# A change to a kernel

A Trainium2 kernel in Tile for eight cores. Each change is traced through the code before it is run; then its result is given, and at the end why.

## The inputs

From the reference program:

~~~python
kernel_name = 'mk_macaron_d1_jaxref_r8_677331'
~~~

The reference program's inputs, by name, type and shape, before any split over the cores:

~~~text
L0_attn_x: bfloat16 [4, 512, 256]
L0_attn_w_qkv: bfloat16 [768, 256]
L0_attn_b_qkv: bfloat16 [768]
L0_attn_w_out: bfloat16 [256, 256]
L0_attn_b_out: bfloat16 [256]
L0_ffn_Wr: bfloat16 [256, 12]
L0_ffn_br: bfloat16 [12]
L0_ffn_w1: bfloat16 [12, 256, 640]
L0_ffn_b1: bfloat16 [12, 640]
L0_ffn_w2: bfloat16 [12, 640, 256]
L0_ffn_b2: bfloat16 [12, 256]
L0_ffn_Wp1: bfloat16 [256, 128]
L0_ffn_bp1: bfloat16 [128]
L0_ffn_Wp2: bfloat16 [128, 1]
L0_ffn_bp2: bfloat16 [1]
~~~

## The kernel

This version passes the check below.

~~~python
import math
from contextlib import ExitStack
import ml_dtypes
import numpy as np
import concourse.bass as bass
import concourse.tile as tile
from concourse import mybir
from concourse.replica_groups import CoreAddress, get_dma_mask_from_physical, logical_to_physical_core_id
F32 = mybir.dt.float32
BF = mybir.dt.bfloat16
F16 = mybir.dt.float16
I32 = mybir.dt.int32
ACT = mybir.ActivationFunctionType
ALU = mybir.AluOpType
AX = mybir.AxisListType
ENG = mybir.EngineType
E, I, D, H = 12, 640, 256, 16
NI = I // 128
NB = 6
GROUPS = [list(range(8))]
def input_shard_spec():
    return {"L0_attn_x": (("core_a", "core_b"), "hbm", None)}
def _tables():
    bf = ml_dtypes.bfloat16
    start = 2.0 ** (-2.0 ** (-(math.log2(H) - 3)))
    slopes = np.array([start ** (i + 1) for i in range(H)], dtype=np.float32)
    lam = np.exp(-slopes.astype(np.float64))
    pos = np.arange(128)
    diff = pos[None, :] - pos[:, None]
    causal = np.where(diff >= 0, lam[:, None, None] ** np.maximum(diff, 0), 0.0)
    mask = np.zeros((128, 4, 4, 128))
    qdec = np.zeros((128, 2, 256))
    ldec = np.zeros((128, 2))
    for h in range(H):
        m, j, r = h // 8, (h % 8) // 2, h % 2
        mask[:, j, 2 * m + r, :] = causal[h]
        p0 = 16 * (h % 8)
        qdec[p0 : p0 + 16, m, :] = lam[h] ** (np.arange(256) + 1.0)[None, :]
        ldec[p0 : p0 + 16, m] = lam[h] ** 128
    kdec = lam[None, :] ** (127.0 - pos[:, None])
    diag = np.kron(np.eye(8), np.ones((16, 1)))
    par = np.stack([(pos // 16) % 2 == 0, (pos // 16) % 2 == 1], 1)
    return {
        "f32": np.concatenate([np.eye(128), kdec, ldec, diag, par], 1).astype(np.float32),
        "b16": np.concatenate([np.eye(128), diff > 0], 1).astype(bf),
        "mask": mask.reshape(128, 2048).astype(bf),
        "qdec": qdec.reshape(128, 512).astype(bf),
        "half": np.stack([np.full((128, 1), float(r % 2)) for r in range(8)]).astype(np.float32),
    }
def kernel(tc, ins, outs):
    nc = tc.nc
    out = outs[0]
    es = ExitStack()
    const = es.enter_context(tc.sbuf_pool(name="const", bufs=1))
    work = es.enter_context(tc.sbuf_pool(name="work", bufs=2))
    hpool = es.enter_context(tc.sbuf_pool(name="hp", bufs=3))
    psum = es.enter_context(tc.psum_pool(name="psum", bufs=1))
    banks = [psum.tile([128, 512], F32, name=f"bank{i}") for i in range(8)]
    turn = [0]
    def ps():
        turn[0] = (turn[0] + 1) % 8
        return banks[turn[0]]
    tabs = {k: nc.inline_tensor(v, name="tab_" + k) for k, v in _tables().items()}
    nc.scalar.preload_act_table_set("natural_log_exp_and_others")
    es.enter_context(tc.manual_schedule(engines={ENG.PE, ENG.Activation, ENG.DVE, ENG.SP}))
    xin = const.tile([128, 2, D], BF, name="xin")
    nc.sync.dma_start(out=xin[:], in_=ins["L0_attn_x"][0].rearrange("(t p) d -> p t d", p=128))
    tf = const.tile([128, 156], F32, name="tf")
    nc.sync.dma_start(out=tf[:], in_=tabs["f32"][:, :])
    ident, kdec, ldec, diag, par = tf[:, 0:128], tf[:, 128:144], tf[:, 144:146], tf[:, 146:154], tf[:, 154:156]
    tb = const.tile([128, 256], BF, name="tb")
    nc.scalar.dma_start(out=tb[:], in_=tabs["b16"][:, :])
    identb, tri = tb[:, 0:128], tb[:, 128:256]
    def count(n, dtype, name, pattern, base, step):
        t = const.tile([128, n], dtype, name=name)
        nc.gpsimd.iota(t[:], pattern, base=base, channel_multiplier=step, allow_small_or_imprecise_dtypes=True)
        return t
    iota = count(256, BF, "iota", [[1, 256]], 1, 0)[:]
    tok = count(2, BF, "tok", [[128, 2]], 1, 1)
    slot = count(NB, F32, "slot", [[128, NB]], 0, 1)[:]
    rows = count(768, F16, "rows", [[1, 768]], 0, 0)
    wr = const.tile([128, 2, E], BF, name="wr")
    nc.scalar.dma_start(out=wr[:], in_=ins["L0_ffn_Wr"][:, :].rearrange("(k p) e -> p k e", p=128))
    brt = const.tile([128, E], BF, name="brt")
    nc.gpsimd.dma_start(out=brt[:], in_=ins["L0_ffn_br"][:].partition_broadcast(128))
    bpad = const.tile([128, I + D], BF, name="bpad")
    nc.vector.memset(bpad[:], 0.0)
    nc.scalar.dma_start(out=bpad[0:E, 0:I], in_=ins["L0_ffn_b1"][:, :])
    nc.scalar.dma_start(out=bpad[0:E, I:], in_=ins["L0_ffn_b2"][:, :])
    brow = const.tile([128, 1024], BF, name="brow")
    esel = const.tile([128, E, 256], BF, name="esel")
    for e in range(E):
        nc.gpsimd.tensor_copy(esel[:, e, :], ident[:, e : e + 1].to_broadcast([128, 256]))
    nc.gpsimd.memset(brow[:], 0.0)
    w1, w2 = [], []
    for e in range(E):
        a = const.tile([128, 2, I], BF, name=f"w1_{e}")
        b = const.tile([128, NI, D], BF, name=f"w2_{e}")
        nc.sync.dma_start(out=a[:], in_=ins["L0_ffn_w1"][e].rearrange("(k p) i -> p k i", p=128))
        nc.sync.dma_start(out=b[:], in_=ins["L0_ffn_w2"][e].rearrange("(k p) d -> p k d", p=128))
        w1.append(a)
        w2.append(b)
    wp1 = const.tile([128, 2, 128], BF, name="wp1")
    nc.sync.dma_start(out=wp1[:], in_=ins["L0_ffn_Wp1"][:, :].rearrange("(k p) f -> p k f", p=128))
    pb = const.tile([128, 3], BF, name="pb")
    nc.sync.dma_start(out=pb[:, 0:1], in_=ins["L0_ffn_bp1"][:].rearrange("(p o) -> p o", o=1))
    nc.sync.dma_start(out=pb[:, 1:2], in_=ins["L0_ffn_Wp2"][:, :])
    nc.sync.dma_start(out=pb[:, 2:3], in_=ins["L0_ffn_bp2"][:].partition_broadcast(128))
    wqkv = const.tile([128, 6, D], BF, name="wqkv")
    nc.sync.dma_start(out=wqkv[:], in_=ins["L0_attn_w_qkv"][:, :].rearrange("(k p) d -> p k d", p=128))
    wo = const.tile([128, 2, D], BF, name="wo")
    nc.sync.dma_start(out=wo[:], in_=ins["L0_attn_w_out"][:, :].rearrange("(k p) d -> p k d", p=128))
    nc.sync.dma_start(out=brow[0:1, 0:768], in_=ins["L0_attn_b_qkv"][:].rearrange("(o f) -> o f", o=1))
    nc.sync.dma_start(out=brow[0:1, 768:1024], in_=ins["L0_attn_b_out"][:].rearrange("(o f) -> o f", o=1))
    qdec = const.tile([128, 2, 256], BF, name="qdec")
    nc.sync.dma_start(out=qdec[:], in_=tabs["qdec"][:, :].rearrange("p (a b) -> p a b", a=2))
    mask = const.tile([128, 4, 512], BF, name="mask")
    nc.sync.dma_start(out=mask[:], in_=tabs["mask"][:, :].rearrange("p (a b) -> p a b", a=4))
    pid = nc.gpsimd.partition_id()
    half = const.tile([128, 1], F32, name="half")
    nc.gpsimd.dma_start(out=half[:], in_=tabs["half"][bass.ds(pid, 1), :, :].rearrange("o p f -> p (o f)"))
    pidv = nc.vector.partition_id()
    base = (pidv // 2) * 2
    basep = (nc.tensor.partition_id() // 2) * 2
    got = [const.tile([128, 3 if n < 2 else 4, D], BF, name=f"got{n}") for n in range(4)]
    onesb = const.tile([128, 128], BF, name="onesb")
    nc.vector.memset(onesb[:], 1.0)
    epsb = const.tile([128, 1], F32, name="epsb")
    nc.vector.memset(epsb[:], 1e-5)
    for b in (4, 6, 7):
        nc.vector.memset(banks[b][:], 0.0)
    def xchg(dst, src):
        with tc.collective(replica_groups=GROUPS, shared_outs=[dst[:]], sems=1) as cc:
            inc = cc.remote_dma_broadcast_einops(dst[:], src, remote_sem=cc.sems[0], repeat="R p f -> S p R f")
            cc.wait_inc(cc.sems[0], inc, acquire=[dst[:]])
    def stats(xt, produce=None, second=None):
        st = work.tile([128, 2, 6], F32, name="lnst")
        mv = work.tile([128, 2, 2], F32, name="lnmv")
        for t in range(2):
            if produce:
                produce(t)
            nc.vector.bn_stats(st[:, t, :], xt[:, t, :])
        for t in range(2):
            nc.vector.bn_aggr(mv[:, t, :], st[:, t, :])
        rstd = work.tile([128, 2], F32, name="rstd")
        nc.scalar.activation(rstd[:], mv[:, :, 1], ACT.Ln, bias=epsb[:])
        nc.scalar.activation(rstd[:], rstd[:], ACT.Exp, scale=-0.5)
        if second:
            second()
        nm = work.tile([128, 2], F32, name="nm")
        nc.vector.scalar_tensor_tensor(nm[:], mv[:, :, 0], -1.0, rstd[:], ALU.mult, ALU.mult)
        return mv, rstd, nm
    def normalize(xt, mv, rstd, nm, split, name="xn"):
        xn = work.tile([128, 2, D], BF, name=name)
        for t in range(2):
            if split and t == 0:
                nc.vector.tensor_scalar(xn[:, t, :], xt[:, t, :], mv[:, t, 0:1], rstd[:, t : t + 1], ALU.subtract, ALU.mult)
            else:
                nc.scalar.activation(xn[:, t, :], xt[:, t, :], ACT.Identity, bias=nm[:, t : t + 1], scale=rstd[:, t : t + 1])
        return xn
    pw = ps()
    for k in range(2):
        nc.tensor.matmul(pw[:, 0:E], onesb[:], wr[:, k, :], start=k == 0, stop=k == 1)
    wsum = const.tile([128, E], F32, name="wsum")
    nc.vector.tensor_copy(wsum[:], pw[:, 0:E])
    def warm(n, bank):
        for _ in range(n):
            nc.tensor.matmul(banks[bank][:], onesb[:], esel[:, 0:2, :].rearrange("p a c -> p (a c)"), start=True, stop=True)
    def ffn(xt, exact, name, during, after, st):
        parts = [work.tile([128, 2, D], BF, name="xhi")]
        if not exact:
            parts.append(work.tile([128, 2, D], BF, name="xlo"))
        hs = []
        for t in range(2):
            bank = ps()
            pt = bank[:].bitcast(BF) if exact else bank[:]
            for k in range(2):
                nc.tensor.transpose(pt[:, k * 128 : k * 128 + 128], xt[:, t, k * 128 : k * 128 + 128], identb if exact else ident)
            src = pt[:, 0:256].rearrange("p (k c) -> p k c", k=2)
            nc.scalar.copy(parts[0][:, :, t * 128 : t * 128 + 128], src)
            hs.append(src)
        mv, rstd, nm = st()
        if exact:
            br = const.tile([128, E], F32, name="br")
            nc.vector.tensor_copy(br[:], brt[:])
            gp["br"] = br
        xn = normalize(xt, mv, rstd, nm, False)
        if not exact:
            for t in range(2):
                c = slice(t * 128, t * 128 + 128)
                nc.vector.tensor_tensor(parts[1][:, :, c], hs[t], parts[0][:, :, c], ALU.subtract)
        shift = work.tile([128, 2, E], F32, name="shift")
        for t in range(2):
            nc.vector.scalar_tensor_tensor(shift[:, t, :], wsum[:], nm[:, t : t + 1], gp["br"][:], ALU.mult, ALU.add)
        pl = ps()
        for t in range(2):
            n = 0
            for part in parts:
                for k in range(2):
                    nc.tensor.matmul(pl[:, t * E : t * E + E], part[:, k, t * 128 : t * 128 + 128], wr[:, k, :],
                                     start=n == 0, stop=n == 2 * len(parts) - 1)
                    n += 1
        warm(2, 7)
        lg = work.tile([128, 2, E], F32, name="lg")
        mx = work.tile([128, 2, 8], F32, name="mx")
        mk = work.tile([128, 2, E], BF, name="mk")
        for t in range(2):
            nc.vector.scalar_tensor_tensor(lg[:, t, :], pl[:, t * E : t * E + E], rstd[:, t : t + 1], shift[:, t, :], ALU.mult, ALU.add)
        for t in range(2):
            nc.vector.max(mx[:, t, :], lg[:, t, :])
        nc.vector.tensor_tensor(mk[:], lg[:], mx[:, :, 2:3].to_broadcast([128, 2, E]), ALU.is_ge)
        pr = banks[6]
        nc.tensor.matmul(pr[:, 24:36], onesb[:], mk[:, 0, :], start=True, stop=False)
        nc.tensor.matmul(pr[:, 24:36], onesb[:], mk[:, 1, :], start=False, stop=True)
        nc.tensor.matmul(pr[:, 0:12], tri, mk[:, 0, :], start=True, stop=True)
        nc.tensor.matmul(pr[:, 12:24], tri, mk[:, 1, :], start=True, stop=False)
        nc.tensor.matmul(pr[:, 12:24], onesb[:], mk[:, 0, :], start=False, stop=True)
        warm(1, 7)
        iv = work.tile([128, 2 * E], I32, name="iv")
        nc.vector.tensor_scalar(iv[0:1, 0:E], pr[0:1, 24:36], 1.0, None, ALU.max)
        pos1 = work.tile([128, 2, E], F32, name="pos1")
        rank = pr[:, 0:24].rearrange("p (t e) -> p t e", t=2)
        nc.vector.scalar_tensor_tensor(pos1[:], rank, 1.0, mk[:], ALU.add, ALU.mult)
        def w(ap, eng, e, two=False):
            return ap.shape_from_register(eng.shape_register(e + (E if two else 0)))
        Yt = const.tile([128, 2, 1024], BF, name="Yt")
        S, X, h = {}, {}, {}
        def onehot(e):
            S[e] = hpool.tile([128, 2, 256], BF, name="S")
            for t in range(2):
                o, i = (S[e][:, t, :], iota) if e < 2 else (w(S[e][:, t, :], nc.vector, e), w(iota, nc.vector, e))
                nc.vector.tensor_scalar(o, i, pos1[:, t, e : e + 1], None, ALU.is_equal)
        def gather(e):
            g = banks[5]
            for k in range(2):
                for t in range(2):
                    nc.tensor.matmul(w(g[:, k * 256 : k * 256 + 256], nc.tensor, e), xn[:, t, k * 128 : k * 128 + 128],
                                     w(S[e][:, t, :], nc.tensor, e), start=t == 0, stop=t == 1)
            X[e] = hpool.tile([128, 2, 256], BF, name="X")
            nc.vector.tensor_copy(w(X[e][:], nc.vector, e, True), w(g[:].rearrange("p (k c) -> p k c", k=2), nc.vector, e, True))
        def up(e):
            h[e] = hpool.tile([128, NI, 256], BF, name="h")
            for i in range(NI):
                bank = banks[4] if i == 4 else banks[e % 2 + 2 * (i // 2)]
                c = (e % 2 if i == 4 else i % 2) * 256
                o = w(bank[:, c : c + 256], nc.tensor, e)
                for k in range(2):
                    nc.tensor.matmul(o, w1[e][:, k, i * 128 : i * 128 + 128], w(X[e][:, k, :], nc.tensor, e), start=k == 0, stop=False)
                nc.tensor.matmul(o, bpad[:, i * 128 : i * 128 + 128], w(esel[:, e, :], nc.tensor, e), start=False, stop=True)
                if i == 1:
                    nc.scalar.activation(w(h[e][:, 0:2, :], nc.scalar, e, True),
                                         w(bank[:].rearrange("p (k c) -> p k c", k=2), nc.scalar, e, True), ACT.Relu)
                elif i == 3:
                    nc.vector.tensor_scalar(w(h[e][:, 2:4, :], nc.vector, e, True),
                                            w(bank[:].rearrange("p (k c) -> p k c", k=2), nc.vector, e, True), 0.0, None, ALU.max)
                elif i == 4:
                    nc.scalar.activation(w(h[e][:, 4, :], nc.scalar, e), w(bank[:, c : c + 256], nc.scalar, e), ACT.Relu)
        def down(e):
            y = banks[6 + e % 2]
            for k in range(2):
                if e == E - 1 and k:
                    y = banks[4]
                o = w(y[:, k * 256 : k * 256 + 256], nc.tensor, e)
                for i in range(NI):
                    nc.tensor.matmul(o, w2[e][:, i, k * 128 : k * 128 + 128], w(h[e][:, i, :], nc.tensor, e), start=i == 0, stop=False)
                nc.tensor.matmul(o, bpad[:, I + k * 128 : I + k * 128 + 128], w(esel[:, e, :], nc.tensor, e), start=False, stop=True)
            if e == E - 1:
                for k in range(2):
                    nc.scalar.copy(Yt[:, k, bass.ds(offr[e], 256)], banks[4 if k else 7][:, k * 256 : k * 256 + 256])
                return
            nc.scalar.copy(Yt[:, :, bass.ds(offr[e], 256)], y[:].rearrange("p (k c) -> p k c", k=2))
        why = "counts of a 0/1 mask over the 256 tokens of the core, clamped to 1..256"
        why2 = "exclusive prefix sums of counts that add up to 768"
        def shapes(eng, et, both):
            _, cnt = nc.values_load_multi_w_load_instructions(iv[0:1, 0:E], engines=[et], min_val=1, max_val=256,
                                                              skip_runtime_bounds_check_because=why)
            one, two, row = eng.to_reg(1), eng.to_reg(2), eng.to_reg(256)
            for g0 in range(0, E, 4):
                eng.move_shape([eng.shape_register(e) for e in range(g0, g0 + 4)],
                               [[(one, cnt[e]), (one, one), (one, one), (one, one)] for e in range(g0, g0 + 4)])
                if both:
                    eng.move_shape([eng.shape_register(E + e) for e in range(g0, g0 + 4)],
                                   [[(one, cnt[e]), (row, two), (one, one), (one, one)] for e in range(g0, g0 + 4)])
        onehot(0)
        onehot(1)
        shapes(nc.tensor, ENG.PE, False)
        shapes(nc.vector, ENG.DVE, True)
        shapes(nc.scalar, ENG.Activation, True)
        gather(0)
        off = work.tile([128, 16 + E], F32, name="off")
        tmp = work.tile([128, 16 + E], F32, name="offb")
        nc.vector.memset(off[:, 0:17], 0.0)
        nc.vector.memset(tmp[:, 0:16], 0.0)
        nc.vector.tensor_copy(off[:, 17 : 16 + E], pr[:, 24:35])
        src, dst = off, tmp
        for sh in (1, 2, 4, 8):
            nc.vector.tensor_tensor(dst[:, 16:], src[:, 16:], src[:, 16 - sh : 16 + E - sh], ALU.add)
            src, dst = dst, src
        offs = src[:, 16:]
        nc.vector.tensor_copy(iv[0:1, E:], offs[0:1, :])
        _, offr = nc.values_load_multi_w_load_instructions(iv[0:1, E:], engines=[ENG.Activation], min_val=0, max_val=768,
                                                           skip_runtime_bounds_check_because=why2)
        up(0)
        mine = work.tile([128, 2 * E], F32, name="mine")
        nc.vector.tensor_copy(mine[:, E:], pr[:, 24:36])
        ex = work.tile([128, 2, E], F32, name="ex")
        nc.vector.tensor_tensor(ex[:], lg[:], mx[:, :, 0:1].to_broadcast([128, 2, E]), ALU.subtract)
        nc.scalar.activation(ex[:], ex[:], ACT.Exp)
        gather(1)
        onehot(2)
        z = work.tile([128, 2, 1], F32, name="z")
        nc.vector.reduce_sum(z[:], ex[:], axis=AX.X)
        nc.vector.reciprocal(z[:], z[:])
        q = work.tile([128, 2, E], F32, name="q")
        nc.vector.scalar_tensor_tensor(q[:], ex[:], 1.0, z[:].to_broadcast([128, 2, E]), ALU.subtract, ALU.mult)
        nc.scalar.activation(q[:], q[:], ACT.Exp)
        up(1)
        gather(2)
        onehot(3)
        nc.vector.tensor_tensor(q[:], q[:], mk[:], ALU.mult)
        s = work.tile([128, 2, 1], F32, name="s")
        nc.vector.reduce_sum(s[:], q[:], axis=AX.X)
        nc.vector.reciprocal(s[:], s[:])
        nc.vector.tensor_tensor(q[:], q[:], s[:].to_broadcast([128, 2, E]), ALU.mult)
        ehl = work.tile([128, 2, 2, E], BF, name="ehl")
        nc.vector.tensor_copy(ehl[:, 0], q[:])
        nc.vector.tensor_tensor(ehl[:, 1], q[:], ehl[:, 0], ALU.subtract)
        down(0)
        up(2)
        gather(3)
        onehot(4)
        pe = banks[6]
        for n in range(4):
            nc.tensor.matmul(pe[:, 0:E], onesb[:], ehl[:, n // 2, n % 2, :], start=n == 0, stop=n == 3)
        nc.vector.tensor_copy(mine[:, 0:E], pe[:, 0:E])
        down(1)
        every = const.tile([128, 8, 2 * E], F32, name="every_" + name)
        xchg(every, mine[:])
        after()
        pm1 = work.tile([128, 2, E], F32, name="pm1")
        nc.vector.tensor_tensor(pm1[:], offs.rearrange("p (o e) -> p o e", o=1).to_broadcast([128, 2, E]), mk[:], ALU.mult)
        nc.vector.tensor_tensor(pm1[:], pm1[:], pos1[:], ALU.add)
        top = work.tile([128, 2, 8], F32, name="top")
        for t in range(2):
            nc.vector.max(top[:, t, :], pm1[:, t, :])
        nc.vector.tensor_scalar(top[:, :, 0:3], top[:, :, 0:3], 1.0, None, ALU.subtract)
        ST = const.tile([128, NB, 256], BF, name="ST")
        hots = {}
        def hot(n):
            t, k = n // 3, n % 3
            hots[n] = const.tile([128, 768], BF, name=f"hot{n}")
            nc.vector.tensor_scalar(hots[n][:], rows[:], top[:, t, k : k + 1], None, ALU.is_equal)
        rt = work.tile([128, NB], F32, name="rt")
        def rowtok():
            pt = banks[5]
            for b in range(NB):
                for n in range(6):
                    nc.tensor.matmul(pt[:, b : b + 1], hots[n][:, b * 128 : b * 128 + 128], tok[:, n // 3 : n // 3 + 1],
                                     start=n == 0, stop=n == 5)
            nc.vector.tensor_copy(rt[:], pt[:, 0:NB])
        def scatter_cols(b):
            nc.vector.tensor_scalar(ST[:, b, :], iota, rt[:, b : b + 1], None, ALU.is_equal)
        ws = work.tile([128, NB], F32, name="ws")
        def rowweights():
            tot = work.tile([128, 2 * E], F32, name="tot")
            nc.vector.tensor_reduce(tot[:], every[:].rearrange("p r f -> p f r"), op=ALU.add, axis=AX.X)
            yield
            nc.vector.tensor_scalar(tot[:, E:], tot[:, E:], 1.0, None, ALU.max)
            yield
            nc.vector.reciprocal(tot[:, E:], tot[:, E:])
            yield
            we = work.tile([128, E + 1], F32, name="we")
            nc.vector.memset(we[:, 0:1], 0.0)
            nc.vector.scalar_tensor_tensor(we[:, 1:], tot[:, 0:E], 0.5, tot[:, E:], ALU.mult, ALU.mult)
            yield
            dw = work.tile([128, E], F32, name="dw")
            nc.vector.tensor_tensor(dw[:], we[:, 1:], we[:, 0:E], ALU.subtract)
            stp = work.tile([128, NB, E], F32, name="stp")
            nc.vector.tensor_tensor(stp[:], slot.rearrange("p (b o) -> p b o", o=1).to_broadcast([128, NB, E]),
                                    offs.rearrange("p (o e) -> p o e", o=1).to_broadcast([128, NB, E]), ALU.is_ge)
            yield
            nc.vector.tensor_tensor(stp[:], stp[:], dw[:].rearrange("p (o e) -> p o e", o=1).to_broadcast([128, NB, E]), ALU.mult)
            yield
            nc.vector.tensor_reduce(ws[:], stp[:], op=ALU.add, axis=AX.X)
            yield
        po, pp = banks[5], banks[4]
        Y = const.tile([128, NB, 256], BF, name="Y")
        def flip(b):
            pt = banks[(0, 2, 1, 3, 0, 2)[b]][:].bitcast(BF)
            for k in range(2):
                nc.tensor.transpose(pt[:, k * 128 : k * 128 + 128], Yt[:, k, b * 128 : b * 128 + 128], identb)
            if b % 2:
                nc.scalar.activation(Y[:, b, :], pt[:, 0:256], ACT.Copy, scale=ws[:, b : b + 1])
            else:
                nc.vector.tensor_scalar(Y[:, b, :], pt[:, 0:256], ws[:, b : b + 1], None, ALU.mult)
        def scatter(b):
            for t in range(2):
                nc.tensor.matmul(po[:, t * 256 : t * 256 + 256], ST[:, b, t * 128 : t * 128 + 128], Y[:, b, :],
                                 start=b == 0 and t == 0 and not exact, stop=b == NB - 1, skip_group_check=True)
        weights = rowweights()
        for e in range(2, E):
            if e + 1 < E:
                up(e + 1)
            if e + 2 < E:
                gather(e + 2)
            if e + 3 < E:
                onehot(e + 3)
            if exact and e >= E - 2:
                warm(2, 5)
            if e == E - 2:
                flip(0)
                flip(1)
            down(e)
            if e < 8:
                hot(e - 2)
            if e == 8:
                rowtok()
            if 5 <= e < 9:
                next(weights, None)
                if e > 5:
                    next(weights, None)
            if e >= 9:
                scatter_cols(2 * e - 18)
                scatter_cols(2 * e - 17)
        if exact:
            for t in range(2):
                nc.tensor.matmul(po[:, t * 256 : t * 256 + 256], identb, xt[:, t, :], start=t == 0, stop=False, skip_group_check=True)
        for b in range(2):
            scatter(b)
        during(0)
        flip(2)
        flip(3)
        flip(4)
        flip(5)
        during(1)
        for b in range(2, 4):
            scatter(b)
        for b in range(NB):
            for k in range(2):
                nc.tensor.matmul(pp[:, k : k + 1], Y[:, b, k * 128 : k * 128 + 128], onesb[:, 0:1],
                                 start=b == 0 and k == 0, stop=b == NB - 1, skip_group_check=True)
        for b in range(4, NB):
            scatter(b)
        pm = work.tile([128, 2, 2], BF, name="pm")
        nc.vector.tensor_copy(pm[:, 0, :], pp[:, 0:2])
        nc.vector.tensor_tensor(pm[:, 1, :], pp[:, 0:2], pm[:, 0, :], ALU.subtract)
        if not exact:
            return po, pm
        pall = const.tile([128, 8, 4], BF, name="pall")
        xchg(pall, pm[:].rearrange("p a k -> p (a k)"))
        turn[0] = 5
        def gate():
            warm(2, 3)
            pooled_gate(pall)
        during(2, po, gate)
        return po, banks[4][:, 8:9]
    gp = {}
    def pooled_gate(pall):
        pu = banks[4]
        for n in range(8):
            nc.tensor.matmul(pu[:, 0:1], wp1[:, n % 2, :], pall[:, bass.ds(basep + n // 4, 1), n % 4 : n % 4 + 1].rearrange("p r f -> p (r f)"),
                             start=n == 0, stop=n == 7)
        u = work.tile([128, 1], F32, name="u")
        nc.scalar.activation(u[:], pu[:, 0:1], ACT.Relu, bias=gp["bp1"][:], scale=1.0 / 256)
        warm(1, 3)
        nc.tensor.matmul(pu[:, 8:9], gp["wp2"][:], u[:], start=True, stop=True)
        return pu[:, 8:9]
    def prep_gate():
        gp["wp2"] = const.tile([128, 128], F32, name="wp2")
        nc.vector.tensor_copy(gp["wp2"][:], pb[:, 1:2].to_broadcast([128, 128]))
        gp["bp1"] = const.tile([128, 1], F32, name="bp1")
        nc.vector.tensor_copy(gp["bp1"][:], pb[:, 0:1])
        gp["zthr"] = const.tile([128, 1], F32, name="zthr")
        nc.vector.tensor_scalar(gp["zthr"][:], pb[:, 2:3], -1.0, math.log(0.7 / 0.3), ALU.mult, ALU.add)
    wT = const.tile([128, 2, 768], BF, name="wT")
    woT = const.tile([128, 2, D], BF, name="woT")
    kh = const.tile([128, 2, H, 32], BF, name="kh")
    vp = const.tile([128, 2, H, 32], BF, name="vp")
    sa = const.tile([128, 2, 8, 16], BF, name="sa")
    sb = const.tile([128, 2, 8, 16], BF, name="sb")
    dh = const.tile([128, 8], F32, name="dh")
    bq = const.tile([128, 4], F32, name="bq")
    x8 = const.tile([128, 2, D], F32, name="x8")
    xb = const.tile([128, 2, D], F32, name="xb")
    spec = {}
    sel = const.tile([128, 2, 128], BF, name="sel")
    ga = const.tile([128, 2], F32, name="ga")
    bkr = const.tile([128, 2, 2], F32, name="bkr")
    onerow = const.tile([128, 256], BF, name="onerow")
    def prep_early():
        nc.gpsimd.memset(onerow[:], 0.0)
        nc.gpsimd.memset(onerow[0:1, :], 1.0)
        nc.gpsimd.memset(kh[:], 0.0)
        nc.gpsimd.memset(vp[:], 0.0)
        for a in got:
            nc.gpsimd.memset(a[:], 0.0)
        nc.scalar.activation(x8[:], xin[:], ACT.Copy, scale=0.8)
    def prep_pair(pair, bank, eng):
        pt = banks[bank][:].bitcast(BF)
        for m in range(2):
            for k in range(2):
                nc.tensor.transpose(pt[:, (k * 2 + m) * 128 : (k * 2 + m) * 128 + 128],
                                    wqkv[:, 2 * pair + m, k * 128 : k * 128 + 128], identb)
        eng(wT[:, :, pair * 256 : pair * 256 + 256], pt[:, 0:512].rearrange("p (k c) -> p k c", k=2))
    def prep_bias():
        pc = banks[6]
        for n in range(4):
            nc.tensor.matmul(pc[:, n : n + 1], brow[:, n * 128 : n * 128 + 128], onerow[:, 0:1], start=True, stop=True)
        nc.vector.tensor_copy(bq[:], pc[:, 0:4])
        for r in range(2):
            nc.vector.tensor_scalar(bkr[:, :, r], bq[:, 2:4], par[:, r : r + 1], None, ALU.mult)
    def tail(stage, po=None, gate=None):
        if stage == 0:
            prep_gate()
            nc.vector.tensor_scalar(dh[:], diag, half[:], None, ALU.mult)
        elif stage == 1:
            prep_pair(0, 6, nc.scalar.copy)
            prep_pair(1, 7, nc.vector.tensor_copy)
        else:
            prep_pair(2, 0, nc.scalar.copy)
            def pick():
                warm(5, 3)
                z = banks[4][:, 8:9]
                for n, op in enumerate((ALU.is_le, ALU.is_gt)):
                    nc.vector.scalar_tensor_tensor(sel[:, n, :], z.to_broadcast([128, 128]), gp["zthr"][:], identb, op, ALU.mult)
                nc.vector.tensor_scalar(ga[:, 0:1], z, gp["zthr"][:], 0.8, ALU.is_gt, ALU.mult)
                nc.vector.tensor_scalar(ga[:, 1:2], ga[:, 0:1], -1.0, 1.0, ALU.mult, ALU.add)
            pv = po[:].rearrange("p (t d) -> p t d", t=2)
            sa_ = stats(pv, second=lambda: [nc.vector.scalar_tensor_tensor(xb[:, t, :], pv[:, t, :], 0.2, x8[:, t, :], ALU.mult, ALU.add) for t in range(2)])
            gate()
            spec["a"] = normalize(pv, *sa_, False, "xna")
            spec["b"] = normalize(xb, *stats(xb, second=pick), True, "xnb")
    def prep_out():
        pt = ps()[:].bitcast(BF)
        for m in range(2):
            for k in range(2):
                nc.tensor.transpose(pt[:, (k * 2 + m) * 128 : (k * 2 + m) * 128 + 128], wo[:, m, k * 128 : k * 128 + 128], identb)
        nc.scalar.copy(woT[:], pt[:, 0:512].rearrange("p (k c) -> p k c", k=2))
    def attention(po1, z):
        hi = work.tile([128, 2, D], BF, name="xhi")
        for k in range(2):
            pt = ps()
            for t in range(2):
                for n, v in enumerate("ab"):
                    nc.tensor.matmul(pt[:, t * 128 : t * 128 + 128], spec[v][:, t, k * 128 : k * 128 + 128], sel[:, n, :], start=n == 0, stop=n == 1)
            if k:
                nc.scalar.copy(hi[:, k, :], pt[:, 0:256])
            else:
                nc.vector.tensor_copy(hi[:, k, :], pt[:, 0:256])
        prep_bias()
        qT = const.tile([128, 2, 256], BF, name="qT")
        kT = const.tile([128, 2, 2, 256], BF, name="kT")
        qd = const.tile([128, 2, 256], BF, name="qd")
        qd1 = const.tile([128, 2, 128], BF, name="qd1")
        pqk = [ps(), ps()]
        for m in range(2):
            for w_ in range(2):
                for k in range(2):
                    nc.tensor.matmul(pqk[m][:, w_ * 256 : w_ * 256 + 256], wT[:, k, w_ * 256 + m * 128 : w_ * 256 + m * 128 + 128],
                                     hi[:, k, :], start=k == 0, stop=k == 1)
        pkv = [ps(), ps()]
        for v in (1, 0):
            for t in range(2):
                c = t * 256
                nc.tensor.matmul(pkv[v][:, c : c + 256], onerow[:, 0:128], brow[:, 256 + v * 256 : 512 + v * 256], start=True, stop=False)
                for k in range(2):
                    nc.tensor.matmul(pkv[v][:, c : c + 256], hi[:, k, t * 128 : t * 128 + 128], wT[:, k, 256 + v * 256 : 512 + v * 256],
                                     start=False, stop=k == 1)
        nc.scalar.activation(qT[:, 0, :], pqk[0][:, 0:256], ACT.Identity, bias=bq[:, 0:1])
        for r in range(2):
            nc.scalar.activation(kT[:, 0, r, :], pqk[0][:, 256:512], ACT.Identity, bias=bkr[:, 0, r : r + 1], scale=par[:, r : r + 1])
        nc.vector.tensor_scalar(qT[:, 1, :], pqk[1][:, 0:256], bq[:, 1:2], None, ALU.add)
        for r in range(2):
            nc.vector.tensor_scalar(kT[:, 1, r, :], pqk[1][:, 256:512], bq[:, 3:4], par[:, r : r + 1], ALU.add, ALU.mult)
        for r in range(2):
            def head(ap):
                return ap.rearrange("p (t h d) -> p t h d", t=2, h=H)[:, :, r::2, :]
            nc.scalar.copy(vp[:, :, r::2, 16 * r : 16 * r + 16], head(pkv[1][:]))
            nc.vector.tensor_tensor(kh[:, :, r::2, 16 * r : 16 * r + 16], head(pkv[0][:]),
                                    kdec[:, r::2].rearrange("p (t h o) -> p t h o", t=1, o=1).to_broadcast([128, 2, 8, 16]), ALU.mult)
        nc.gpsimd.tensor_tensor(qd1[:], qT[:, :, 128:256], qdec[:, :, 0:128], ALU.mult)
        nc.gpsimd.tensor_tensor(qd[:], qT[:], qdec[:], ALU.mult)
        sc = const.tile([128, 2, 4, 4, 128], BF, name="sc")
        raw = const.tile([128, 5, 512], BF, name="raw")
        nr = [0]
        def scores(t, js):
            for j in js:
                pS = ps()
                for m in range(2):
                    for r in range(2):
                        c = (2 * m + r) * 128
                        nc.tensor.matmul(pS[:, c : c + 128], kT[32 * j : 32 * j + 32, m, r, t * 128 : t * 128 + 128],
                                         qT[32 * j : 32 * j + 32, m, t * 128 : t * 128 + 128], start=True, stop=True)
                d_ = sc[:, t, j, :, :].rearrange("p i s -> p (i s)")
                n = nr[0]
                if (t * 4 + j) not in (0, 3, 6):
                    nc.scalar.copy(raw[:, n, :], pS[:])
                    (nc.gpsimd if n in (0, 2) else nc.vector).tensor_tensor(d_, raw[:, n, :], mask[:, j, :], ALU.mult)
                    nr[0] += 1
                else:
                    nc.vector.tensor_tensor(d_, pS[:], mask[:, j, :], ALU.mult)
        pv = ps()
        for t in range(2):
            for m in range(2):
                for r in range(2):
                    for j in range(4):
                        c = (t * 2 + m) * 16
                        h = 8 * m + 2 * j + r
                        nc.tensor.matmul(pv[32 * j : 32 * j + 32, c : c + 16], kh[:, t, h, :], vp[:, t, h, 16 * r : 16 * r + 16],
                                         start=t == 0 and m == 0 and r == 0, stop=r == 1, skip_group_check=True)
        kv = work.tile([128, 2, 2, 16], F32, name="kv")
        nc.vector.tensor_copy(kv[:].rearrange("p t m d -> p (t m d)"), pv[:, 0:64])
        ls = work.tile([128, 2, 16], F32, name="ls")
        nc.vector.tensor_tensor(ls[:], kv[:, 0], ldec.rearrange("p (m o) -> p m o", o=1).to_broadcast([128, 2, 16]), ALU.mult)
        lsb = work.tile([128, 2, 16], BF, name="lsb")
        nc.vector.tensor_tensor(lsb[:], ls[:], kv[:, 1], ALU.add)
        lall = const.tile([128, 8, 32], BF, name="lall")
        xchg(lall, lsb[:].rearrange("p m d -> p (m d)"))
        for t in range(2):
            nc.scalar.activation(x1[:, t, :], xin[:, t, :], ACT.Copy, scale=ga[:, 0:1])
        for t in range(2):
            nc.vector.scalar_tensor_tensor(x1[:, t, :], po1[:, t * 256 : t * 256 + 256], ga[:, 1:2], x1[:, t, :], ALU.mult, ALU.add)
        ps()
        scores(0, range(4))
        nc.vector.tensor_tensor(sb[:], kv[:, 0].rearrange("p m (o d) -> p m o d", o=1).to_broadcast([128, 2, 8, 16]),
                                diag.rearrange("p (a j o) -> p a j o", a=1, o=1).to_broadcast([128, 2, 8, 16]), ALU.mult)
        scores(1, range(4))
        prep_out()
        po = ps()
        oT = const.tile([128, 2, 256], BF, name="oT")
        for t in range(2):
            for j in range(4):
                for m in range(2):
                    for r in range(2):
                        c = m * 256 + t * 128
                        nc.tensor.matmul(po[32 * j : 32 * j + 32, c : c + 128], vp[:, t, 8 * m + 2 * j + r, :], sc[:, t, j, 2 * m + r, :],
                                         start=t == 0 and m == 0 and r == 0, stop=False, skip_group_check=True)
        for m in range(2):
            nc.tensor.matmul(po[:, m * 256 + 128 : m * 256 + 256], sb[:, m].rearrange("p j d -> p (j d)"), qd1[:, m, :],
                             start=False, stop=False, skip_group_check=True)
        nc.vector.tensor_tensor(sa[:], lall[:, bass.ds(base, 1), :].rearrange("p r (m o d) -> p (r m) o d", m=2, o=1).to_broadcast([128, 2, 8, 16]),
                                dh[:].rearrange("p (a j o) -> p a j o", a=1, o=1).to_broadcast([128, 2, 8, 16]), ALU.mult)
        for m in range(2):
            nc.tensor.matmul(po[:, m * 256 : m * 256 + 256], sa[:, m].rearrange("p j d -> p (j d)"), qd[:, m, :],
                             start=False, stop=True, skip_group_check=True)
        pw = [ps(), ps()]
        for t in range(2):
            src = po[:].rearrange("p (m t s) -> p m t s", m=2, t=2)[:, :, t, :]
            (nc.vector.tensor_copy if t else nc.scalar.copy)(oT[:, :, t * 128 : t * 128 + 128], src)
            nc.tensor.matmul(pw[t][:, 0:256], onerow[:, 0:128], brow[:, 768:1024], start=True, stop=False)
        for t in range(2):
            for m in range(2):
                nc.tensor.matmul(pw[t][:, 0:256], oT[:, m, t * 128 : t * 128 + 128], woT[:, m, :], start=False, stop=m == 1)
        return pw
    x1 = const.tile([128, 2, D], F32, name="x1")
    x2 = const.tile([128, 2, D], F32, name="x2")
    pw = attention(*ffn(xin, True, "a", tail, prep_early, lambda: stats(xin)))
    def residual(t):
        nc.vector.tensor_tensor(x2[:, t, :], pw[t][:, 0:256], x1[:, t, :], ALU.add)
    pre = stats(x2, residual)
    po, pm = ffn(x2, False, "b", lambda *a: None, lambda: None, lambda: pre)
    pall = const.tile([128, 8, 4], BF, name="pallb")
    x3 = const.tile([128, 2, D], BF, name="x3")
    xh = const.tile([128, 2, D], F32, name="xh")
    with tc.collective(replica_groups=GROUPS, shared_outs=[pall[:]] + [a[:] for a in got], sems=5) as cc:
        inc = cc.remote_dma_broadcast_einops(pall[:], pm[:].rearrange("p a k -> p (a k)"), remote_sem=cc.sems[4], repeat="R p f -> S p R f")
        for t in range(2):
            nc.vector.tensor_tensor(xh[:, t, :], po[:, t * 256 : t * 256 + 256], x2[:, t, :], ALU.add)
        cc.wait_inc(cc.sems[4], inc, acquire=[pall[:]])
        warm(2, 3)
        g = work.tile([128, 1], F32, name="g")
        nc.vector.tensor_scalar(g[:], pooled_gate(pall), gp["zthr"][:], -0.8, ALU.is_gt, ALU.mult)
        for t in range(2):
            nc.vector.scalar_tensor_tensor(x3[:, t, :], po[:, t * 256 : t * 256 + 256], g[:], xh[:, t, :], ALU.mult, ALU.add)
        for arm in tc.SwitchCoreId([ENG.Pool], n=128):
            r = arm.logical % 8
            chip = arm.logical - r
            p0 = logical_to_physical_core_id(chip, 0)
            to = CoreAddress.from_physical(p0)
            for t in range(2):
                if r:
                    n = 2 * (r // 4) + t
                    cc.remote_dma(got[n][:, r % 4 - (r < 4), :], x3[:, t, :], remote_sem=cc.sems[n], pid=to.pnc, routing_id=to.rid,
                                  dma_engine_mask=get_dma_mask_from_physical(arm.pa.phys, p0))
                else:
                    for far in range(2):
                        total = sum(get_dma_mask_from_physical(logical_to_physical_core_id(chip + q, 0), p0).bit_count()
                                    for q in range(4 * far + (not far), 4 * far + 4))
                        cc.wait_inc(cc.sems[2 * far + t], total, acquire=[got[2 * far + t][:]])
    res = out[:, :, :].rearrange("b (h t p) d -> p (b h) t d", h=2, t=2)
    nc.sync.dma_start(out=res[:, 0:1], in_=x3[:].rearrange("p (o t) d -> p o t d", o=1))
    for n in range(2):
        for t in range(2):
            (nc.scalar if t else nc.sync).dma_start(out=res[:, 4 * n + (not n) : 4 * n + 4, t, :], in_=got[2 * n + t][:])
    es.close()
~~~

## The check

Each version is built for the chip and then run in the instruction-level simulator with its race detector on. The run must end, and the outputs must be finite and agree with the reference within bounds. A version can fail by a data race, a semaphore race, a deadlock, NaN or inf, wrong values, a read of memory that it has not written, or a refusal by the build. The simulator fills memory that was never written with NaN and refuses most reads of bytes that still belong to an earlier tile. Tile gives a tile its slot at its first write; tiles of one tag take their slots in the order in which the code first writes them, while other ready work may be reordered; a deadlock over slots is found when the kernel is built.

## Change 1, to the kernel above

~~~diff
--- before.py
+++ after.py
@@ -41,7 +41,7 @@
     diag = np.kron(np.eye(8), np.ones((16, 1)))
     par = np.stack([(pos // 16) % 2 == 0, (pos // 16) % 2 == 1], 1)
     return {
-        "f32": np.concatenate([np.eye(128), kdec, ldec, diag, par], 1).astype(np.float32),
+        "f32": np.concatenate([np.eye(128), kdec, ldec, diag, par, pos[:, None] % 32 == np.arange(E)[None, :]], 1).astype(np.float32),
         "b16": np.concatenate([np.eye(128), diff > 0], 1).astype(bf),
         "mask": mask.reshape(128, 2048).astype(bf),
         "qdec": qdec.reshape(128, 512).astype(bf),
@@ -65,9 +65,9 @@
     es.enter_context(tc.manual_schedule(engines={ENG.PE, ENG.Activation, ENG.DVE, ENG.SP}))
     xin = const.tile([128, 2, D], BF, name="xin")
     nc.sync.dma_start(out=xin[:], in_=ins["L0_attn_x"][0].rearrange("(t p) d -> p t d", p=128))
-    tf = const.tile([128, 156], F32, name="tf")
+    tf = const.tile([128, 168], F32, name="tf")
     nc.sync.dma_start(out=tf[:], in_=tabs["f32"][:, :])
-    ident, kdec, ldec, diag, par = tf[:, 0:128], tf[:, 128:144], tf[:, 144:146], tf[:, 146:154], tf[:, 154:156]
+    ident, kdec, ldec, diag, par, rep = tf[:, 0:128], tf[:, 128:144], tf[:, 144:146], tf[:, 146:154], tf[:, 154:156], tf[:, 156:168]
     tb = const.tile([128, 256], BF, name="tb")
     nc.scalar.dma_start(out=tb[:], in_=tabs["b16"][:, :])
     identb, tri = tb[:, 0:128], tb[:, 128:256]
@@ -85,12 +85,14 @@
     nc.gpsimd.dma_start(out=brt[:], in_=ins["L0_ffn_br"][:].partition_broadcast(128))
     bpad = const.tile([128, I + D], BF, name="bpad")
     nc.vector.memset(bpad[:], 0.0)
-    nc.scalar.dma_start(out=bpad[0:E, 0:I], in_=ins["L0_ffn_b1"][:, :])
-    nc.scalar.dma_start(out=bpad[0:E, I:], in_=ins["L0_ffn_b2"][:, :])
+    for j in range(4):
+        nc.scalar.dma_start(out=bpad[32 * j : 32 * j + E, 0:I], in_=ins["L0_ffn_b1"][:, :])
+    for j in range(2):
+        nc.scalar.dma_start(out=bpad[32 * j : 32 * j + E, I:], in_=ins["L0_ffn_b2"][:, :])
     brow = const.tile([128, 1024], BF, name="brow")
     esel = const.tile([128, E, 256], BF, name="esel")
     for e in range(E):
-        nc.gpsimd.tensor_copy(esel[:, e, :], ident[:, e : e + 1].to_broadcast([128, 256]))
+        nc.gpsimd.tensor_copy(esel[:, e, :], rep[:, e : e + 1].to_broadcast([128, 256]))
     nc.gpsimd.memset(brow[:], 0.0)
     w1, w2 = [], []
     for e in range(E):
@@ -238,15 +240,25 @@
                                      w(S[e][:, t, :], nc.tensor, e), start=t == 0, stop=t == 1)
             X[e] = hpool.tile([128, 2, 256], BF, name="X")
             nc.vector.tensor_copy(w(X[e][:], nc.vector, e, True), w(g[:].rearrange("p (k c) -> p k c", k=2), nc.vector, e, True))
+        def bias(e, j, out, c, start):
+            nc.tensor.matmul(out, bpad[32 * j : 32 * j + 32, c : c + 128], w(esel[32 * j : 32 * j + 32, e, :], nc.tensor, e),
+                             start=start, stop=False, skip_group_check=True)
+        def hidden(e, i):
+            bank = banks[4] if i == 4 else banks[e % 2 + 2 * (i // 2)]
+            c = (e % 2 if i == 4 else i % 2) * 256
+            return bank, c, w(bank[:, c : c + 256], nc.tensor, e)
+        def last_bias(e, j):
+            bias(e, j, hidden(e, 4)[2], 512, True)
         def up(e):
             h[e] = hpool.tile([128, NI, 256], BF, name="h")
+            for i in range(4):
+                bias(e, i, hidden(e, i)[2], i * 128, i % 2 == 0)
+            if e < 2:
+                last_bias(e, 0)
             for i in range(NI):
-                bank = banks[4] if i == 4 else banks[e % 2 + 2 * (i // 2)]
-                c = (e % 2 if i == 4 else i % 2) * 256
-                o = w(bank[:, c : c + 256], nc.tensor, e)
+                bank, c, o = hidden(e, i)
                 for k in range(2):
-                    nc.tensor.matmul(o, w1[e][:, k, i * 128 : i * 128 + 128], w(X[e][:, k, :], nc.tensor, e), start=k == 0, stop=False)
-                nc.tensor.matmul(o, bpad[:, i * 128 : i * 128 + 128], w(esel[:, e, :], nc.tensor, e), start=False, stop=True)
+                    nc.tensor.matmul(o, w1[e][:, k, i * 128 : i * 128 + 128], w(X[e][:, k, :], nc.tensor, e), start=False, stop=k == 1, skip_group_check=True)
                 if i == 1:
                     nc.scalar.activation(w(h[e][:, 0:2, :], nc.scalar, e, True),
                                          w(bank[:].rearrange("p (k c) -> p k c", k=2), nc.scalar, e, True), ACT.Relu)
@@ -256,19 +268,20 @@
                 elif i == 4:
                     nc.scalar.activation(w(h[e][:, 4, :], nc.scalar, e), w(bank[:, c : c + 256], nc.scalar, e), ACT.Relu)
         def down(e):
-            y = banks[6 + e % 2]
+            y = [banks[4 if e == E - 1 and k else 6 + e % 2] for k in range(2)]
+            o = [w(y[k][:, k * 256 : k * 256 + 256], nc.tensor, e) for k in range(2)]
             for k in range(2):
-                if e == E - 1 and k:
-                    y = banks[4]
-                o = w(y[:, k * 256 : k * 256 + 256], nc.tensor, e)
+                bias(e, k, o[k], I + k * 128, k == 0 or e == E - 1)
+            if e + 2 < E:
+                last_bias(e + 2, 2)
+            for k in range(2):
                 for i in range(NI):
-                    nc.tensor.matmul(o, w2[e][:, i, k * 128 : k * 128 + 128], w(h[e][:, i, :], nc.tensor, e), start=i == 0, stop=False)
-                nc.tensor.matmul(o, bpad[:, I + k * 128 : I + k * 128 + 128], w(esel[:, e, :], nc.tensor, e), start=False, stop=True)
+                    nc.tensor.matmul(o[k], w2[e][:, i, k * 128 : k * 128 + 128], w(h[e][:, i, :], nc.tensor, e), start=False, stop=i == NI - 1, skip_group_check=True)
             if e == E - 1:
                 for k in range(2):
                     nc.scalar.copy(Yt[:, k, bass.ds(offr[e], 256)], banks[4 if k else 7][:, k * 256 : k * 256 + 256])
                 return
-            nc.scalar.copy(Yt[:, :, bass.ds(offr[e], 256)], y[:].rearrange("p (k c) -> p k c", k=2))
+            nc.scalar.copy(Yt[:, :, bass.ds(offr[e], 256)], y[0][:].rearrange("p (k c) -> p k c", k=2))
         why = "counts of a 0/1 mask over the 256 tokens of the core, clamped to 1..256"
         why2 = "exclusive prefix sums of counts that add up to 768"
         def shapes(eng, et, both):
@@ -405,8 +418,6 @@
                 gather(e + 2)
             if e + 3 < E:
                 onehot(e + 3)
-            if exact and e >= E - 2:
-                warm(2, 5)
             if e == E - 2:
                 flip(0)
                 flip(1)
~~~

### Trace

1. The hunks in order.
 - `_tables`: 12 columns are appended to "f32", giving 1 at partition p, column e where p % 32 == e.
 - `tf` grows from 156 to 168 columns; `rep` is `tf[:, 156:168]`.
 - `bpad`: b1 is loaded at partitions 0, 32, 64, 96, and b2 at 0, 32.
 - `esel` is copied from `rep` instead of `ident`.
 - `bias`, `hidden` and `last_bias` are new. `up` issues four 32-row bias matmuls first (plus `last_bias` for e < 2), then the w1 matmuls with `start=False`.
 - `down` issues two bias matmuls first, then `last_bias(e + 2, 2)` into bank 4, then the w2 matmuls.
 - `warm(2, 5)` is removed from the expert loop.

2. Table widths: 128 + 16 + 2 + 8 + 2 = 156, plus 12 is 168. The slice 156:168 matches E = 12. The boolean block concatenates with floats and is cast by `.astype(np.float32)`. `tf` grows by 48 bytes per partition, so no space sum is needed.

3. Does a 32-row slice select the right bias row? For j = 2, e = 5, `esel[64:96, 5, :]` is 1 only at partition 69, and `bpad[69]` holds b1 row 5 from the DMA to `bpad[64:76]`. Rows 76 to 95 stay zero from `nc.vector.memset(bpad[:], 0.0)`. For b2, j is only 0 or 1 in `down`, and both copies are loaded. `last_bias(e + 2, 2)` takes column 512 of b1, loaded for all four j. Values are right. The memset precedes the DMAs in the code, and Tile orders those overlapping writes. `warm` also reads `esel`, but only to overwrite scratch banks.

4. Written-bits in `up`. For e = 0, i = 0 goes to bank 0, columns 0 up, with start; i = 1 to bank 0, columns 256 up, without. The Trainium skill's PSUM page says a starting matmul clears the bits of the whole 2 KiB bank on the quadrants it writes, so i = 1 finds clear bits and overwrites. Taken in issue order, the w1 matmuls then add. i = 2 and i = 3 do the same in bank 2. For e = 11 the banks are 1 and 3. Counts match, because every output of expert e uses shape register e. The arithmetic is right if issue order holds.

5. Does the early `last_bias` lose a half-finished sum in bank 4? Sequence: `up(0)` writes columns 0 to 255; `up(1)` starts columns 256 to 511 after `up(0)` has finished accumulating. `down(0)` starts expert 2 in columns 0 up; `up(2)` adds to it. Only then does `down(1)` start expert 3 in columns 256 up. In the loop at e = 5, `up(6)` completes the bias placed by `down(4)`, then `down(5)` starts expert 7. The last is `down(9)` for expert 11, consumed by `up(11)` at e = 10. No start falls between a bias and its sum, since gather uses bank 5, flips at e = 10 use banks 0 and 2, and `pp` is touched later. This closes.

6. `down(11)`: `y` is bank 7 for k = 0 and bank 4 for k = 1, both with start because of `k == 0 or e == E - 1`. Expert 11's hidden sum in bank 4 was finished by `up(11)`, and its ACT read is a tracked dependency. For e < 11 both halves share bank 6 or 7, with start only on k = 0; the second half overwrites on cleared bits. `Yt` copies read the full 512 columns, including stale columns; banks 4, 6, 7 were set to zero at the beginning and hold finite numbers after that.

7. Removal of `warm(2, 5)`: it wrote throwaway data to bank 5. The residual matmul into `po` starts at t = 0, clears the bank, and t = 1 overwrites. No value or wait was supplied by the removed calls, so nothing is lost except activity on the engine.

8. Now the neighbours on TensorE. The old bias matmuls contracted 128 rows, so consecutive matmuls used the whole array. The new ones contract `bpad[32 * j : 32 * j + 32, ...]`, hence row tile j. In `up(0)` the back-to-back issues are:
 - row tile 0 → bank 0, columns 0 up;
 - row tile 1 → bank 0, columns 256 up;
 - row tile 2 → bank 2, columns 0 up;
 - row tile 3 → bank 2, columns 256 up;
 - row tile 0 → bank 4.
Is anything put between the first two? The loop `for i in range(4): bias(e, i, hidden(e, i)[2], i * 128, i % 2 == 0)` issues them adjacent, and no full-array matmul lies between.

9. Are these two writes ordered by the queue? The Trainium skill on TensorE says matmuls in distinct row groups run concurrently, starting about 4 ns apart and finishing in order. Its PSUM page says different row tiles may not access one bank at the same time, that software must synchronise them, and that such writes raise error 1004 at four or more columns and silently wrong sums at one or two. Disjoint columns do not help, because the clash is over bank and quadrant; both outputs cover all 128 partitions. Tile adds no semaphore between two TensorE instructions that write one tile, only queue order, which does not suffice across these row tiles.

10. Could the count be so small that no overlap occurs? The counts lie in 1..256 and total 768 over 12 experts, an average of 64 columns, far longer than a 4 ns stagger. `down(0)` repeats the pattern: `bias(0, 0)` on row tile 0 and `bias(0, 1)` on row tile 1, both in bank 6. `last_bias(2, 2)` next to them goes to bank 4 and is separate. `down(11)` uses banks 7 and 4 and is also clean.

11. Comparison inside the kernel: `scores` also uses row tiles, `kT[32 * j : 32 * j + 32, ...]`, but each j takes a fresh bank from `ps()`, so adjacent row tiles never share one there. The new pairs have no such separation.

12. Deadlock or slots: no tag or semaphore is added. PE order under the manual schedule is such that `last_bias` waits only on ACT reads issued earlier (`h[e]` and `h[e + 1]`, piece 4). Those ACT reads need no later PE work.

13. Weighing: values, bits and order of sums work out on paper. The fault is the pair of adjacent row tiles writing one bank, first met in `up(0)` in bank 0 and present in every later `up`. The forecast is a PSUM bank conflict reported as a race; the remaining doubt is whether the detector models concurrency between row tiles.

Verdict before the run: it fails with a data race (chance of passing: 27 in 100).

### Result

The version was refused by the build.

~~~text
AssertionError: this matmul with shape_from_register operands is refused. Verified on hardware, with 128 partitions in rhs and in out at tile_position (0, 0): bf16 without a perf_mode; fp8 DoubleRow / DoubleRowSwInterleave without is_transpose. Got perf_mode=None, rhs dtype bfloat16, 32 partitions in rhs and 128 in out at (0, 0), is_transpose=false on TRN2
~~~

## Trying a fix

The message accepts a bf16 matmul with register-shaped operands only with 128 partitions in rhs and out; it got 32 in rhs and 128 in out at (0, 0). That fits `bias(0, 0, ...)` in `up(0)`: `esel[32 * j : 32 * j + 32, e, :]` gives 32 partitions, and both it and `out` go through `w`. The slice in `bias` set this off. A repair must keep 32 rows but give these matmuls fixed shapes: each half bank has 256 columns, the full width of `esel`. Returning to 128 rows would undo the aim and add the replicated biases repeatedly. The clash of steps 8 and 9 would remain, so biases sharing a bank within one `up` or `down` also get one row tile: `i // 2` in `up`, 0 in `down` before the last expert.

~~~diff
--- before.py
+++ after.py
@@ -242,20 +242,21 @@
             nc.vector.tensor_copy(w(X[e][:], nc.vector, e, True), w(g[:].rearrange("p (k c) -> p k c", k=2), nc.vector, e, True))
         def bias(e, j, out, c, start):
-            nc.tensor.matmul(out, bpad[32 * j : 32 * j + 32, c : c + 128], w(esel[32 * j : 32 * j + 32, e, :], nc.tensor, e),
+            nc.tensor.matmul(out, bpad[32 * j : 32 * j + 32, c : c + 128], esel[32 * j : 32 * j + 32, e, :],
                              start=start, stop=False, skip_group_check=True)
         def hidden(e, i):
             bank = banks[4] if i == 4 else banks[e % 2 + 2 * (i // 2)]
             c = (e % 2 if i == 4 else i % 2) * 256
-            return bank, c, w(bank[:, c : c + 256], nc.tensor, e)
+            return bank, c, bank[:, c : c + 256]
         def last_bias(e, j):
             bias(e, j, hidden(e, 4)[2], 512, True)
         def up(e):
             h[e] = hpool.tile([128, NI, 256], BF, name="h")
-            for i in range(4):
-                bias(e, i, hidden(e, i)[2], i * 128, i % 2 == 0)
+            for i in (0, 2, 1, 3):
+                bias(e, i // 2, hidden(e, i)[2], i * 128, i % 2 == 0)
             if e < 2:
                 last_bias(e, 0)
             for i in range(NI):
                 bank, c, o = hidden(e, i)
+                o = w(o, nc.tensor, e)
                 for k in range(2):
                     nc.tensor.matmul(o, w1[e][:, k, i * 128 : i * 128 + 128], w(X[e][:, k, :], nc.tensor, e), start=False, stop=k == 1, skip_group_check=True)
@@ -272,5 +273,5 @@
             o = [w(y[k][:, k * 256 : k * 256 + 256], nc.tensor, e) for k in range(2)]
             for k in range(2):
-                bias(e, k, o[k], I + k * 128, k == 0 or e == E - 1)
+                bias(e, k if e == E - 1 else 0, y[k][:, k * 256 : k * 256 + 256], I + k * 128, k == 0 or e == E - 1)
             if e + 2 < E:
                 last_bias(e + 2, 2)
~~~

Every register-shaped matmul again has 128 partitions. Fixed biases fill only their own 256 columns, and the counted sums add inside them; the readers of hidden sums stop at the count, and the extra `Yt` columns are finite. Adjacent row tiles now use different banks, and full-array matmuls share rows with each bias. The order 0, 2, 1, 3 still starts each bank once. No tile grows. The remaining risk is how the check treats fixed and register-shaped writes or mixed row heights in one bank. Chance of passing: 77 in 100.

The patched version passed the check.

The run confirms that 32-row bias matmuls of fixed shape build and give right values; it does not test the new row-tile placement alone, nor was the patched version run on a chip. The patch cures the fault. It gives up the register-limited bias width, and part of the row spread: `up` uses two row tiles instead of four for its first four biases, and `down` before the last expert uses one instead of two for its two biases. The copy of b1 at partition 96 now has no use and can go.

## Why change 1 failed

The rule comes from the build's message: a bf16 matmul may take its shape from registers only in the full-height form at tile position (0, 0). Before the change the bias matmul had that form, with `bpad[:, i * 128 : i * 128 + 128]` and `w(esel[:, e, :], nc.tensor, e)`.

A second hazard, which no run reached, is that of steps 8 and 9. Its rule is that two row tiles of one tiling mode may not write one bank and quadrant at the same time, and queue order does not keep them apart.

On a chip. The build refuses this version, so no program exists and nothing reaches a chip.

The trace in hindsight. Step 3 is the place. It tested whether `bpad[32 * j : 32 * j + 32, ...]` picks the right row and did not ask whether a register-shaped `rhs` may have 32 partitions. Steps 8 to 10 then took the instruction as buildable and argued about its neighbours.

The printed code gave a warning: every matmul through `w(..., nc.tensor, e)` in the passing kernel has a 128-partition `rhs`, including a bias that needs only E = 12 rows. Step 11's `scores`, which does use 32-row slices, has no register shape. The combination was therefore new, though the limit itself could be learned only from the message.

The hazard of steps 8 and 9 is supported by the Trainium skill's PSUM page, but the version that has it was never simulated. The patched version avoids it by giving biases that share a bank within one `up` or `down` one row tile. Step 13's forecast of a data race was one stage too late: the build refused the version before any detector ran.

Step 12's phrase that `last_bias` waits only on ACT reads is incomplete: in `up(0)` and `up(1)` it also comes after the DVE reads of `pl`, which `ps()` places in bank 4, and in the first `ffn` after the DVE memset of that bank.

To carry over. When a matmul whose operand shape comes from a register is cut to fewer partitions, check first whether the builder accepts that partition count with register shapes, and look whether any passing call already combines the two.
